# A change to a kernel

A Trainium2 kernel in Tile for eight cores. Each change is traced through the code before it is run; then its result is given, and at the end why.

## The inputs

From the reference program:

~~~python
kernel_name = 'mk_cond_resid_d2_seqx_r8_b22b8f'
~~~

The reference program's inputs, by name, type and shape, before any split over the cores:

~~~text
x: bfloat16 [32, 128, 128]
fside_Bx1x1024x16_0: bfloat16 [32, 1, 128, 16]
cond_1024: bfloat16 [32, 128]
L0_cond_W: bfloat16 [128, 128]
L0_cond_fc_bias: bfloat16 [128]
L1_cond_gate_w: bfloat16 [384, 4]
L1_cond_gate_b: bfloat16 [4]
L1_cond_time_w: bfloat16 [128, 8]
L1_cond_time_b: bfloat16 [8]
L1_cond_ew1: bfloat16 [4, 128, 512]
L1_cond_eb1: bfloat16 [4, 512]
L1_cond_ew2: bfloat16 [4, 512, 128]
L1_cond_eb2: bfloat16 [4, 128]
L1_cond_sw1: bfloat16 [128, 512]
L1_cond_sb1: bfloat16 [512]
L1_cond_sw2: bfloat16 [512, 128]
L1_cond_sb2: bfloat16 [128]
~~~

## The kernel

This version passes the check below.

~~~python
import numpy as np
import ml_dtypes
import concourse.bass as bass
import concourse.tile as tile
from concourse import mybir
from concourse.libnrt import (
    PhysicalAddress,
    get_dma_mask_from_physical,
    logical_to_physical_core_id,
)
ACT = mybir.ActivationFunctionType
OP = mybir.AluOpType
AX = mybir.AxisListType
ENG = mybir.EngineType
BF = mybir.dt.bfloat16
F32 = mybir.dt.float32
U32 = mybir.dt.uint32
B = 4
L = 128
D = 128
E = 4
H = 512
NC = 4
R = 16
T = B * L
LH = 42
WB = H + 128
NFULL, NHP, NWP = 128.0, 86.0, 86.0
NEG = -1.0e9
WARM = 10
def input_shard_spec():
    core = ("core_a", "core_b", "hbm")
    return {
        "x": (core, None, None),
        "fside_Bx1x1024x16_0": (core, None, None, None),
        "cond_1024": (core, None),
    }
def _small_constants():
    c = np.zeros((128, 8), np.float32)
    for b in range(B):
        c[b * R : (b + 1) * R, b] = 1.0 / (128.0 * 16.0)
        c[64 + b, b] = 1.0
    c[68, 0:4] = 1.0
    c[0:3, 4:8] = 1.0
    c[1, 4 + 1] = 0.0
    c[0, 4 + 2] = 0.0
    return c.astype(ml_dtypes.bfloat16)
def _big_constants():
    c = np.zeros((128, 640), np.float32)
    v = c[:, 0:512].reshape(128, NC, L)
    for k in range(NC):
        v[k, k, :] = 1.0
    v[32, :, LH : 2 * LH] = 1.0
    v[64, :, 0:LH] = 1.0
    c[0, 512 : 512 + LH] = 1.0
    c[1, 512 + LH : 512 + 2 * LH] = 1.0
    c[2, 512 + 2 * LH : 640] = 1.0
    return c.astype(ml_dtypes.bfloat16)
def kernel(tc: tile.TileContext, ins: dict, outs: list) -> None:
    nc = tc.nc
    out = outs[0]
    x, fs, cond = ins["x"], ins["fside_Bx1x1024x16_0"], ins["cond_1024"]
    g = lambda n: ins["L1_cond_" + n]
    cs_d = nc.inline_tensor(_small_constants(), name="consts_small")
    cb_d = nc.inline_tensor(_big_constants(), name="consts_big")
    gat = [nc.dram_tensor(f"gather{b}", [8, L * D], BF) for b in range(B)]
    with (
        tc.sbuf_pool(name="w", bufs=1) as wp,
        tc.psum_pool(name="ps", bufs=1) as pp,
    ):
        def S(shape, dt, name):
            return wp.tile(shape, dt, name=name)
        def P(shape, dt, name, tag="big"):
            return pp.tile(shape, dt, name=name, tag=tag, bufs={"big": 5, "a": 2, "small": 1}[tag])
        x_sb = S([128, 4, 128], BF, "x_sb")
        v_sb = S([128, 128], BF, "v_sb")
        w_sb = S([128, 128], BF, "w_sb")
        ident = S([128, 128], BF, "ident")
        warm = S([128, 512], BF, "warm")
        lh_aug = S([128, 128], BF, "lh_aug")
        rh_aug = S([128, B, L], BF, "rh_aug")
        cs = S([128, 8], BF, "cs")
        cb = S([128, 640], BF, "cb")
        condT = S([128, B], BF, "condT")
        sw1 = S([128, H], BF, "sw1")
        sb1b = S([128, NC], BF, "sb1b")
        ew1 = S([128, E, WB], BF, "ew1")
        ew2 = S([128, E, WB], BF, "ew2")
        sw2 = S([128, NC, D], BF, "sw2")
        sb2x = S([128, D], BF, "sb2x")
        gw = S([128, 3, E], BF, "gw")
        gb = S([128, E], BF, "gb")
        tw = S([128, 2 * E], BF, "tw")
        tb = S([128, 2 * E], BF, "tb")
        ones = S([128, 128], F32, "ones")
        z8 = S([128, B, 8], F32, "z8")
        with tc.manual_schedule(engines={ENG.PE, ENG.Activation, ENG.DVE, ENG.Pool, ENG.SP}):
            nc.vector.memset(warm[:], 0.0)
            nc.vector.memset(v_sb[:], 0.0)
            nc.vector.memset(lh_aug[:], 0.0)
            nc.vector.memset(rh_aug[64:128, :, :], 0.0)
            nc.gpsimd.memset(ident[:], 1.0)
            nc.gpsimd.affine_select(out=ident[:], in_=ident[:], pattern=[[-1, 128]], compare_op=OP.is_equal,
                                    fill=0.0, base=0, channel_multiplier=1)
            nc.vector.memset(ones[:], 1.0)
            nc.vector.memset(z8[:], -3.0e38)
            dg = S([128, 1], F32, "dg")
            nc.scalar.activation(dg[:], warm[:, 0:1], ACT.Gelu)
            nc.sync.dma_start(out=x_sb[:], in_=x[:, :, :].flatten().rearrange("(p j i) -> p j i", p=128, j=4))
            nc.sync.dma_start(out=v_sb[:, 0:64].rearrange("i (b r) -> i b r", b=B), in_=fs[:, 0, :, :].rearrange("b i r -> i b r"))
            nc.sync.dma_start(out=w_sb[:], in_=ins["L0_cond_W"][:, :])
            nc.sync.dma_start(out=lh_aug[64:68, :], in_=cond[:, :])
            nc.sync.dma_start(out=sw1[:], in_=g("sw1")[:, :])
            nc.sync.dma_start(out=gw[:], in_=g("gate_w")[:, :].rearrange("(c p) e -> p c e", p=128))
            nc.scalar.dma_start(out=cs[:], in_=cs_d[:, :])
            nc.sync.dma_start(out=ew1[:, :, 0:H], in_=g("ew1")[:, :, :].rearrange("e d h -> d e h"))
            nc.sync.dma_start(out=sw2[:], in_=g("sw2")[:, :].rearrange("(p c) d -> p c d", c=NC))
            nc.sync.dma_start(out=cb[:], in_=cb_d[:, :])
            nc.sync.dma_start(out=ew2[:, :, 0:H].rearrange("p e (c d) -> p e c d", c=NC), in_=g("ew2")[:, :, :].rearrange("e (p c) d -> p e c d", c=NC))
            nc.gpsimd.dma_start(out=lh_aug[68:69, :], in_=ins["L0_cond_fc_bias"][:].unsqueeze(0))
            nc.gpsimd.dma_start(out=condT[:], in_=cond[:, :].rearrange("b d -> d b"), allow_slow_non_contiguous=True)
            nc.gpsimd.dma_start(out=tw[:], in_=g("time_w")[:, :])
            nc.gpsimd.dma_start(out=sb1b[:], in_=g("sb1")[:].rearrange("(p c) -> p c", c=NC))
            nc.gpsimd.dma_start(out=tb[:], in_=g("time_b")[:].unsqueeze(0).to_broadcast([128, 2 * E]))
            nc.gpsimd.dma_start(out=gb[:], in_=g("gate_b")[:].unsqueeze(0).to_broadcast([128, E]))
            nc.gpsimd.memset(ew1[:, :, H:WB], 0.0)
            nc.gpsimd.memset(ew1[32:33, 1, H:WB], NEG)
            nc.gpsimd.memset(ew1[64:65, 2, H:WB], NEG)
            for e in range(E):
                nc.gpsimd.dma_start(out=ew1[0:NC, e, H:WB], in_=g("eb1")[e, :].rearrange("(p c) -> c p", c=NC), allow_slow_non_contiguous=True)
            nc.gpsimd.memset(sb2x[:], 0.0)
            nc.gpsimd.dma_start(out=sb2x[0:3, :], in_=g("sb2")[:].unsqueeze(0).to_broadcast([3, D]))
            nc.gpsimd.memset(ew2[:, :, H:WB], 0.0)
            nc.gpsimd.dma_start(out=ew2[0:3, :, H:WB], in_=g("eb2")[:, :].unsqueeze(0).to_broadcast([3, E, D]))
            wm_ps = P([128, 512], F32, "wm_ps", "a")
            for _ in range(WARM):
                nc.tensor.matmul(wm_ps[:], warm[:, 0:128], warm[:], start=True, stop=True)
            xT = S([128, T], BF, "xT")
            xTv = xT[:].rearrange("i (p j) -> i j p", j=4)
            xp = [P([128, 2, 128], BF, f"xp{h}") for h in range(2)]
            for j in range(4):
                nc.tensor.transpose(xp[j // 2][:, j % 2, :], x_sb[:, j, :], ident[:])
            nc.vector.tensor_copy(xTv[:, 0:2, :], xp[0][:])
            nc.scalar.copy(xTv[:, 2:4, :], xp[1][:])
            sm_ps = P([128, 256], BF, "sm_ps", "small")
            nc.tensor.transpose(sm_ps[:, 0:128], v_sb[:], ident[:])
            nc.tensor.transpose(sm_ps[:, 128:256], w_sb[:], ident[:])
            wT = S([128, 128], BF, "wT")
            nc.scalar.copy(lh_aug[0:64, :], sm_ps[0:64, 0:128])
            nc.scalar.copy(wT[:], sm_ps[:, 128:256])
            nc.gpsimd.tensor_copy(rh_aug[64:96, :, :], cs[64:96, 0:4].unsqueeze(2).to_broadcast([32, B, L]))
            x1T = S([128, T], BF, "x1T")
            rhf = rh_aug[:].rearrange("q b l -> q (b l)")
            zps, yps = [], []
            for h in range(2):
                z1_ps = P([128, 2, L], F32, f"z1_ps{h}")
                nc.tensor.matmul(z1_ps[:].rearrange("q b l -> q (b l)"), v_sb[:], xT[:, h * 256:(h + 1) * 256], start=True, stop=True)
                zps.append(z1_ps)
            for h in range(2):
                nc.vector.tensor_tensor(rh_aug[0:64, 2 * h:2 * h + 2, :], zps[h][0:64, :, :],
                                        cs[0:64, 2 * h:2 * h + 2].unsqueeze(2).to_broadcast([64, 2, L]), OP.mult)
            for h in range(2):
                y_ps = P([128, 256], F32, f"y_ps{h}")
                nc.tensor.matmul(y_ps[:], wT[:], xT[:, h * 256:(h + 1) * 256], start=True, stop=False)
                yps.append(y_ps)
            sig = S([128, B], F32, "sig")
            nc.scalar.activation(sig[:], condT[:], ACT.Tanh, scale=0.5)
            for h in range(2):
                sl = slice(h * 256, (h + 1) * 256)
                nc.tensor.matmul(yps[h][:], lh_aug[:], rhf[:, sl], start=False, stop=True)
            for h in range(2):
                sl = slice(h * 256, (h + 1) * 256)
                gl = wp.tile([128, 256], BF, name="gl", bufs=2)
                nc.scalar.activation(gl[:], yps[h][:], ACT.Gelu)
                if h == 0:
                    silu = S([128, B], F32, "silu")
                    nc.vector.scalar_tensor_tensor(silu[:], sig[:], 1.0, condT[:], OP.add, OP.mult)
                    pm = S([128, B, 2 * E], F32, "pm")
                    nc.vector.scalar_tensor_tensor(pm[:], silu[:].unsqueeze(2).to_broadcast([128, B, 2 * E]), 0.5,
                                                   tw[:].unsqueeze(1).to_broadcast([128, B, 2 * E]), OP.mult, OP.mult)
                    G = S([128, 3, E], F32, "G")
                    ga = S([128, E], F32, "ga")
                    nc.vector.tensor_scalar(ga[:], gw[:, 0, :], 1.0 / NFULL, None, OP.mult)
                    nc.vector.scalar_tensor_tensor(G[:, 0, :], gw[:, 1, :], 1.0 / NHP, ga[:], OP.mult, OP.add)
                    nc.vector.scalar_tensor_tensor(G[:, 1, :], gw[:, 2, :], 1.0 / NWP, ga[:], OP.mult, OP.add)
                    nc.vector.scalar_tensor_tensor(G[:, 2, :], gw[:, 2, :], 1.0 / NWP, G[:, 0, :], OP.mult, OP.add)
                    mod_ps = P([128, B, 2 * E], F32, "mod_ps", "small")
                    nc.tensor.matmul(mod_ps[:].rearrange("p b e -> p (b e)"), ones[:], pm[:].rearrange("p b e -> p (b e)"), start=True, stop=True)
                nc.vector.tensor_tensor(x1T[:, sl], gl[:], xT[:, sl], OP.add)
            x1b = x1T[:].rearrange("d (b l) -> d b l", b=B)
            segs = S([128, B, 3], F32, "segs")
            for h in range(2):
                bs = slice(2 * h, 2 * h + 2)
                nc.vector.tensor_reduce(segs[:, bs, 0:2], x1b[:, bs, 0:2 * LH].rearrange("d b (s l) -> d b s l", s=2), AX.X, OP.add)
                nc.vector.tensor_reduce(segs[:, bs, 2], x1b[:, bs, 2 * LH:L], AX.X, OP.add)
            pg = S([128, 3, B, E], F32, "pg")
            nc.vector.tensor_tensor(pg[:], segs[:].rearrange("d b s -> d s b").unsqueeze(3).to_broadcast([128, 3, B, E]),
                                    G[:].unsqueeze(2).to_broadcast([128, 3, B, E]), OP.mult)
            sc1 = S([128, B, E], F32, "sc1")
            nc.vector.scalar_tensor_tensor(sc1[:], mod_ps[:, :, 0:4], 1.0, tb[:, 0:4].unsqueeze(1).to_broadcast([128, B, E]), OP.add, OP.add)
            sh1 = S([128, B, E], F32, "sh1")
            nc.vector.tensor_tensor(sh1[:], mod_ps[:, :, 4:8], tb[:, 4:8].unsqueeze(1).to_broadcast([128, B, E]), OP.add)
            sft = S([128, B, E], F32, "sft")
            nc.vector.tensor_tensor(sft[:], sc1[:], gb[:].unsqueeze(1).to_broadcast([128, B, E]), OP.mult)
            nc.vector.tensor_tensor(sft[:], sft[:], sh1[:], OP.add)
            sb1 = S([128, NC], F32, "sb1")
            nc.gpsimd.tensor_copy(sb1[:], sb1b[:])
            hs = S([128, NC, T], BF, "hs")
            sw1v = sw1[:].rearrange("d (p c) -> d c p", c=NC)
            def shared1(c):
                h_ps = P([128, T], F32, "h_ps")
                nc.tensor.matmul(h_ps[:], sw1v[:, c, :], x1T[:], start=True, stop=True)
                return h_ps
            def shared_act(c, h_ps):
                nc.scalar.activation(hs[:, c, :], h_ps[:], ACT.Gelu_apprx_tanh, bias=sb1[:, c:c + 1])
            hps = [shared1(0), shared1(1)]
            shared_act(0, hps[0])
            lg_ps = P([128, B, E], F32, "lg_ps", "small")
            for s in range(3):
                nc.tensor.matmul(lg_ps[:].rearrange("p b e -> p (b e)"), ones[:], pg[:, s, :, :].rearrange("p b e -> p (b e)"),
                                 start=(s == 0), stop=(s == 2))
            hps += [shared1(2), shared1(3)]
            shared_act(1, hps[1])
            zt = S([128, B, E], F32, "zt")
            nc.vector.tensor_tensor(zt[:], lg_ps[:], sc1[:], OP.mult)
            nc.vector.tensor_tensor(z8[:, :, 0:4], zt[:], sft[:], OP.add)
            vmax = S([128, B, 8], F32, "vmax")
            idx = [S([128, 8], U32, f"idx{b}") for b in range(B)]
            for b in range(B):
                nc.vector.max(vmax[:, b, :], z8[:, b, :])
            for b in range(B):
                nc.vector.max_index(idx[b][:], vmax[:, b, :], z8[:, b, :])
            df = S([128, B, E], F32, "df")
            nc.vector.tensor_tensor(df[:], vmax[:, :, 0:4], vmax[:, :, 0:1].to_broadcast([128, B, E]), OP.subtract)
            th = S([128, B, E], F32, "th")
            nc.scalar.activation(th[:], df[:], ACT.Tanh, scale=0.5)
            shared_act(2, hps[2])
            shared_act(3, hps[3])
            a_ps = [P([128, 2, D], F32, f"a_ps{i}", "a") for i in range(2)]
            def acc(b):
                return a_ps[b % 2][:, b // 2, :]
            def residual():
                for b in range(B):
                    nc.tensor.matmul(acc(b), x1T[:, b * L:(b + 1) * L], ident[:], start=(b < 2), stop=False, skip_group_check=True)
                    nc.tensor.matmul(acc(b), cb[:, 512:640], sb2x[:], start=False, stop=False, skip_group_check=True)
            def shared2(c):
                for b in range(B):
                    nc.tensor.matmul(acc(b), hs[:, c, b * L:(b + 1) * L], sw2[:, c, :], start=False, stop=False, skip_group_check=True)
            why = "max_index over four gate logits followed by -3e38 padding: the top two are below four"
            ew1f = ew1[:].rearrange("d e h -> d (e h)")
            ew2f = ew2[:].rearrange("p e c -> p (e c)")
            regs = {}
            w1s, w2s, hp = {}, {}, {}
            def fetch1(b):
                _, vals = nc.values_load_multi_w_load_instructions(
                    idx[b][0:1, 0:2], engines={ENG.DVE}, min_val=0, max_val=3, skip_runtime_bounds_check_because=why)
                for k in range(2):
                    off = nc.vector.snap(vals[k] * WB)
                    regs[b, k] = off
                    w1s[b, k] = S([128, WB], BF, f"w1s{b}{k}")
                    nc.vector.tensor_copy(w1s[b, k][:], ew1f[:, bass.ds(off, WB)])
            def fetch2(b, wk):
                for k in range(2):
                    w2s[b, k] = S([128, WB], BF, f"w2s{b}{k}")
                    nc.vector.tensor_scalar(w2s[b, k][:], ew2f[:, bass.ds(regs[b, k], WB)], wk[:, b, k:k + 1], None, OP.mult)
            def up(b, k):
                p_ps = P([128, NC, L], F32, "p_ps")
                wv = w1s[b, k][:, 0:H].rearrange("d (p c) -> d c p", c=NC)
                nc.tensor.matmul(p_ps[:].rearrange("p c l -> p (c l)"), w1s[b, k][:, H:WB], cb[:, 0:512], start=True, stop=False, skip_group_check=True)
                for c in range(NC):
                    nc.tensor.matmul(p_ps[:, c, :], wv[:, c, :], x1T[:, b * L:(b + 1) * L], start=False, stop=(c == NC - 1), skip_group_check=True)
                hp[b, k] = S([128, NC, L], BF, f"hp{b}{k}")
                nc.scalar.activation(hp[b, k][:], p_ps[:], ACT.Gelu_apprx_tanh)
            def down(b, k):
                nc.tensor.matmul(acc(b), cb[:, 512:640], w2s[b, k][:, H:WB], start=False, stop=False, skip_group_check=True)
                for c in range(NC):
                    nc.tensor.matmul(acc(b), hp[b, k][:, c, :], w2s[b, k][:, c * D:(c + 1) * D], start=False,
                                     stop=(k == 1 and c == NC - 1), skip_group_check=True)
            for b in range(2):
                fetch1(b)
            den = S([128, B, E], F32, "den")
            nc.vector.tensor_scalar(den[:], th[:], -1.0, 1.0, OP.mult, OP.add)
            nc.vector.reciprocal(den[:], den[:])
            ex = S([128, B, E], F32, "ex")
            nc.vector.scalar_tensor_tensor(ex[:], th[:], 1.0, den[:], OP.add, OP.mult)
            zs = S([128, B], F32, "zs")
            nc.vector.tensor_reduce(zs[:], ex[:], AX.X, OP.add)
            e12 = S([128, B], F32, "e12")
            nc.vector.tensor_tensor(e12[:], ex[:, :, 0], ex[:, :, 1], OP.add)
            fetch1(2)
            nc.vector.scalar_tensor_tensor(zs[:], zs[:], 1e-8, e12[:], OP.mult, OP.add)
            nc.vector.reciprocal(zs[:], zs[:])
            wk = S([128, B, 2], F32, "wk")
            nc.vector.tensor_tensor(wk[:], ex[:, :, 0:2], zs[:].unsqueeze(2).to_broadcast([128, B, 2]), OP.mult)
            fetch1(3)
            nc.gpsimd.tensor_tensor(ew2[0:3, :, H:WB], ew2[0:3, :, H:WB], cs[0:3, 4:8].unsqueeze(2).to_broadcast([3, E, D]), OP.mult)
            for b in range(B):
                fetch2(b, wk)
            o_sb = [S([128, D], BF, f"o_sb{b}") for b in range(B)]
            residual()
            shared2(0)
            up(0, 0)
            shared2(1)
            up(0, 1)
            shared2(2)
            up(1, 0)
            shared2(3)
            up(1, 1)
            down(0, 0)
            down(0, 1)
            nc.vector.tensor_copy(o_sb[0][:], acc(0))
            up(2, 0)
            up(2, 1)
            down(1, 0)
            down(1, 1)
            nc.vector.tensor_copy(o_sb[1][:], acc(1))
            up(3, 0)
            up(3, 1)
            down(2, 0)
            down(2, 1)
            nc.vector.tensor_copy(o_sb[2][:], acc(2))
            down(3, 0)
            down(3, 1)
            nc.vector.tensor_copy(o_sb[3][:], acc(3))
        phys_of = {n4: [logical_to_physical_core_id(lg, n4, trn_type="TRN2") for lg in range(128)] for n4 in (0, 1)}
        outv = out[:, :, :].rearrange("(r b) l d -> b r (l d)", b=B)
        with tc.collective(replica_groups=[list(range(8))], shared_outs=[t[:, :] for t in gat], sems=B) as cc:
            for arm in tc.SwitchCoreId([ENG.Pool, ENG.SP]):
                ph = phys_of[arm.node_id_4 & 1]
                rank = arm.logical % 8
                lg0 = arm.logical % 128
                root = ph[lg0 - rank]
                mask = lambda r: get_dma_mask_from_physical(ph[lg0 - rank + r], root)
                if rank == 0:
                    total = sum(mask(r).bit_count() for r in range(1, 8))
                    cc.wait_entry_barrier(synchronizes=[t[:, :] for t in gat])
                    for b in range(B):
                        nc.sync.dma_start(out=out[b, :, :], in_=o_sb[b][:])
                        cc.wait_inc(cc.sems[b], total, acquire=[gat[b][:, :]])
                        nc.sync.dma_start(
                            out=outv[b, 1:8, :].rearrange("r (q e) -> q r e", q=16),
                            in_=gat[b][1:8, :].rearrange("r (q e) -> q r e", q=16))
                else:
                    pa = PhysicalAddress.from_phys(root)
                    for b in range(B):
                        cc.remote_dma(gat[b][rank, :].rearrange("(p e) -> p e", p=128), o_sb[b][:], remote_sem=cc.sems[b],
                                      pid=pa.pnc, routing_id=pa.rid, dma_engine_mask=mask(rank))
~~~

## The check

Each version is built for the chip and then run in the instruction-level simulator with its race detector on. The run must end, and the outputs must be finite and agree with the reference within bounds. A version can fail by a data race, a semaphore race, a deadlock, NaN or inf, wrong values, a read of memory that it has not written, or a refusal by the build. The simulator fills memory that was never written with NaN and refuses most reads of bytes that still belong to an earlier tile. Tile gives a tile its slot at its first write; tiles of one tag take their slots in the order in which the code first writes them, while other ready work may be reordered; a deadlock over slots is found when the kernel is built.

## Change 1, to the kernel above

~~~diff
--- before.py
+++ after.py
@@ -27,7 +27,8 @@
 WB = H + 128
 NFULL, NHP, NWP = 128.0, 86.0, 86.0
 NEG = -1.0e9
-WARM = 10
+PAD = -1.0e38 / 128
+WARM = 6
 def input_shard_spec():
     core = ("core_a", "core_b", "hbm")
     return {
@@ -39,12 +40,16 @@
     c = np.zeros((128, 8), np.float32)
     for b in range(B):
         c[b * R : (b + 1) * R, b] = 1.0 / (128.0 * 16.0)
-        c[64 + b, b] = 1.0
-    c[68, 0:4] = 1.0
     c[0:3, 4:8] = 1.0
     c[1, 4 + 1] = 0.0
     c[0, 4 + 2] = 0.0
     return c.astype(ml_dtypes.bfloat16)
+def _batch_constants():
+    c = np.zeros((64, B, L), np.float32)
+    for b in range(B):
+        c[b, b, :] = 1.0
+    c[4] = 1.0
+    return c.reshape(64, B * L).astype(ml_dtypes.bfloat16)
 def _big_constants():
     c = np.zeros((128, 640), np.float32)
     v = c[:, 0:512].reshape(128, NC, L)
@@ -62,6 +67,7 @@
     x, fs, cond = ins["x"], ins["fside_Bx1x1024x16_0"], ins["cond_1024"]
     g = lambda n: ins["L1_cond_" + n]
     cs_d = nc.inline_tensor(_small_constants(), name="consts_small")
+    cr_d = nc.inline_tensor(_batch_constants(), name="consts_batch")
     cb_d = nc.inline_tensor(_big_constants(), name="consts_big")
     gat = [nc.dram_tensor(f"gather{b}", [8, L * D], BF) for b in range(B)]
     with (
@@ -81,57 +87,59 @@
         rh_aug = S([128, B, L], BF, "rh_aug")
         cs = S([128, 8], BF, "cs")
         cb = S([128, 640], BF, "cb")
-        condT = S([128, B], BF, "condT")
         sw1 = S([128, H], BF, "sw1")
-        sb1b = S([128, NC], BF, "sb1b")
+        sw2 = S([128, NC, D], BF, "sw2")
         ew1 = S([128, E, WB], BF, "ew1")
-        ew2 = S([128, E, WB], BF, "ew2")
-        sw2 = S([128, NC, D], BF, "sw2")
-        sb2x = S([128, D], BF, "sb2x")
+        ew2 = S([128, E, NC, D], BF, "ew2")
+        misc = S([128, D], BF, "misc")
+        eb2m = S([3, E, D], BF, "eb2m")
+        wb = S([128, B, D], BF, "wb")
         gw = S([128, 3, E], BF, "gw")
         gb = S([128, E], BF, "gb")
         tw = S([128, 2 * E], BF, "tw")
         tb = S([128, 2 * E], BF, "tb")
         ones = S([128, 128], F32, "ones")
-        z8 = S([128, B, 8], F32, "z8")
+        sft8 = S([128, B, 8], F32, "sft8")
+        pgs = S([128, B, 8], F32, "pgs")
+        rhf = rh_aug[:].rearrange("q b l -> q (b l)")
         with tc.manual_schedule(engines={ENG.PE, ENG.Activation, ENG.DVE, ENG.Pool, ENG.SP}):
             nc.vector.memset(warm[:], 0.0)
-            nc.vector.memset(v_sb[:], 0.0)
-            nc.vector.memset(lh_aug[:], 0.0)
-            nc.vector.memset(rh_aug[64:128, :, :], 0.0)
+            nc.vector.memset(v_sb[:, 64:128], 0.0)
+            nc.vector.memset(lh_aug[64:128, :], 0.0)
+            nc.vector.memset(ew1[:, :, H:WB], 0.0)
+            nc.vector.memset(ew1[32:33, 1, H:WB], NEG)
+            nc.vector.memset(ew1[64:65, 2, H:WB], NEG)
+            nc.vector.memset(misc[:], 0.0)
+            nc.vector.memset(cb[64:128, :], 0.0)
+            nc.vector.memset(ones[:], 1.0)
+            nc.vector.memset(sft8[:], PAD)
+            nc.vector.memset(pgs[:], 0.0)
+            nc.vector.memset(wb[:], 0.0)
             nc.gpsimd.memset(ident[:], 1.0)
             nc.gpsimd.affine_select(out=ident[:], in_=ident[:], pattern=[[-1, 128]], compare_op=OP.is_equal,
                                     fill=0.0, base=0, channel_multiplier=1)
-            nc.vector.memset(ones[:], 1.0)
-            nc.vector.memset(z8[:], -3.0e38)
-            dg = S([128, 1], F32, "dg")
-            nc.scalar.activation(dg[:], warm[:, 0:1], ACT.Gelu)
+            dg = S([128, 2], F32, "dg")
+            nc.scalar.activation(dg[:, 0:1], warm[:, 0:1], ACT.Gelu)
             nc.sync.dma_start(out=x_sb[:], in_=x[:, :, :].flatten().rearrange("(p j i) -> p j i", p=128, j=4))
             nc.sync.dma_start(out=v_sb[:, 0:64].rearrange("i (b r) -> i b r", b=B), in_=fs[:, 0, :, :].rearrange("b i r -> i b r"))
             nc.sync.dma_start(out=w_sb[:], in_=ins["L0_cond_W"][:, :])
             nc.sync.dma_start(out=lh_aug[64:68, :], in_=cond[:, :])
+            nc.sync.dma_start(out=cs[:], in_=cs_d[:, :])
+            nc.sync.dma_start(out=rhf[64:128, :], in_=cr_d[:, :])
+            nc.sync.dma_start(out=lh_aug[68:69, :], in_=ins["L0_cond_fc_bias"][:].unsqueeze(0))
             nc.sync.dma_start(out=sw1[:], in_=g("sw1")[:, :])
-            nc.sync.dma_start(out=gw[:], in_=g("gate_w")[:, :].rearrange("(c p) e -> p c e", p=128))
-            nc.scalar.dma_start(out=cs[:], in_=cs_d[:, :])
             nc.sync.dma_start(out=ew1[:, :, 0:H], in_=g("ew1")[:, :, :].rearrange("e d h -> d e h"))
-            nc.sync.dma_start(out=sw2[:], in_=g("sw2")[:, :].rearrange("(p c) d -> p c d", c=NC))
-            nc.sync.dma_start(out=cb[:], in_=cb_d[:, :])
-            nc.sync.dma_start(out=ew2[:, :, 0:H].rearrange("p e (c d) -> p e c d", c=NC), in_=g("ew2")[:, :, :].rearrange("e (p c) d -> p e c d", c=NC))
-            nc.gpsimd.dma_start(out=lh_aug[68:69, :], in_=ins["L0_cond_fc_bias"][:].unsqueeze(0))
-            nc.gpsimd.dma_start(out=condT[:], in_=cond[:, :].rearrange("b d -> d b"), allow_slow_non_contiguous=True)
+            nc.sync.dma_start(out=sw2[:], in_=g("sw2")[:, :].rearrange("(c p) d -> p c d", c=NC))
+            nc.sync.dma_start(out=cb[0:65, :], in_=cb_d[0:65, :])
+            nc.sync.dma_start(out=ew2[:], in_=g("ew2")[:, :, :].rearrange("e (c p) d -> p e c d", c=NC))
             nc.gpsimd.dma_start(out=tw[:], in_=g("time_w")[:, :])
-            nc.gpsimd.dma_start(out=sb1b[:], in_=g("sb1")[:].rearrange("(p c) -> p c", c=NC))
+            nc.gpsimd.dma_start(out=gw[:], in_=g("gate_w")[:, :].rearrange("(c p) e -> p c e", p=128))
             nc.gpsimd.dma_start(out=tb[:], in_=g("time_b")[:].unsqueeze(0).to_broadcast([128, 2 * E]))
             nc.gpsimd.dma_start(out=gb[:], in_=g("gate_b")[:].unsqueeze(0).to_broadcast([128, E]))
-            nc.gpsimd.memset(ew1[:, :, H:WB], 0.0)
-            nc.gpsimd.memset(ew1[32:33, 1, H:WB], NEG)
-            nc.gpsimd.memset(ew1[64:65, 2, H:WB], NEG)
-            for e in range(E):
-                nc.gpsimd.dma_start(out=ew1[0:NC, e, H:WB], in_=g("eb1")[e, :].rearrange("(p c) -> c p", c=NC), allow_slow_non_contiguous=True)
-            nc.gpsimd.memset(sb2x[:], 0.0)
-            nc.gpsimd.dma_start(out=sb2x[0:3, :], in_=g("sb2")[:].unsqueeze(0).to_broadcast([3, D]))
-            nc.gpsimd.memset(ew2[:, :, H:WB], 0.0)
-            nc.gpsimd.dma_start(out=ew2[0:3, :, H:WB], in_=g("eb2")[:, :].unsqueeze(0).to_broadcast([3, E, D]))
+            nc.gpsimd.dma_start(out=misc[32:36, :], in_=g("sb1")[:].rearrange("(c p) -> c p", c=NC))
+            nc.gpsimd.dma_start(out=ew1[0:NC, :, H:WB], in_=g("eb1")[:, :].rearrange("e (c p) -> c e p", c=NC))
+            nc.gpsimd.dma_start(out=misc[0:3, :], in_=g("sb2")[:].unsqueeze(0).to_broadcast([3, D]))
+            nc.gpsimd.dma_start(out=eb2m[:], in_=g("eb2")[:, :].unsqueeze(0).to_broadcast([3, E, D]))
             wm_ps = P([128, 512], F32, "wm_ps", "a")
             for _ in range(WARM):
                 nc.tensor.matmul(wm_ps[:], warm[:, 0:128], warm[:], start=True, stop=True)
@@ -142,15 +150,17 @@
                 nc.tensor.transpose(xp[j // 2][:, j % 2, :], x_sb[:, j, :], ident[:])
             nc.vector.tensor_copy(xTv[:, 0:2, :], xp[0][:])
             nc.scalar.copy(xTv[:, 2:4, :], xp[1][:])
-            sm_ps = P([128, 256], BF, "sm_ps", "small")
+            sm_ps = P([128, 256], BF, "sm_ps", "a")
             nc.tensor.transpose(sm_ps[:, 0:128], v_sb[:], ident[:])
             nc.tensor.transpose(sm_ps[:, 128:256], w_sb[:], ident[:])
             wT = S([128, 128], BF, "wT")
             nc.scalar.copy(lh_aug[0:64, :], sm_ps[0:64, 0:128])
             nc.scalar.copy(wT[:], sm_ps[:, 128:256])
-            nc.gpsimd.tensor_copy(rh_aug[64:96, :, :], cs[64:96, 0:4].unsqueeze(2).to_broadcast([32, B, L]))
             x1T = S([128, T], BF, "x1T")
-            rhf = rh_aug[:].rearrange("q b l -> q (b l)")
+            sp = P([128, 128], F32, "sp", "small")
+            condT, sb1T = sp[:, 0:4], sp[:, 4:8]
+            mod_ps = sp[:, 8:8 + 8 * B].rearrange("p (b e) -> p b e", b=B)
+            lg_ps = sp[:, 40:40 + 8 * B]
             zps, yps = [], []
             for h in range(2):
                 z1_ps = P([128, 2, L], F32, f"z1_ps{h}")
@@ -163,78 +173,80 @@
                 y_ps = P([128, 256], F32, f"y_ps{h}")
                 nc.tensor.matmul(y_ps[:], wT[:], xT[:, h * 256:(h + 1) * 256], start=True, stop=False)
                 yps.append(y_ps)
+            nc.tensor.matmul(condT, lh_aug[:], ident[:, 64:68], start=True, stop=True)
             sig = S([128, B], F32, "sig")
-            nc.scalar.activation(sig[:], condT[:], ACT.Tanh, scale=0.5)
+            nc.scalar.activation(sig[:], condT, ACT.Tanh, scale=0.5)
             for h in range(2):
                 sl = slice(h * 256, (h + 1) * 256)
                 nc.tensor.matmul(yps[h][:], lh_aug[:], rhf[:, sl], start=False, stop=True)
+            gl = []
+            for h in range(2):
+                gl.append(S([128, 256], BF, f"gl{h}"))
+                nc.scalar.activation(gl[h][:], yps[h][:], ACT.Gelu)
+            nc.scalar.activation(dg[:, 1:2], warm[:, 0:1], ACT.Gelu_apprx_tanh)
+            silu = S([128, B], F32, "silu")
+            nc.vector.scalar_tensor_tensor(silu[:], sig[:], 1.0, condT, OP.add, OP.mult)
+            pm = S([128, B, 2 * E], F32, "pm")
+            nc.vector.scalar_tensor_tensor(pm[:], silu[:].unsqueeze(2).to_broadcast([128, B, 2 * E]), 0.5,
+                                           tw[:].unsqueeze(1).to_broadcast([128, B, 2 * E]), OP.mult, OP.mult)
+            nc.tensor.matmul(mod_ps.rearrange("p b e -> p (b e)"), ones[:], pm[:].rearrange("p b e -> p (b e)"), start=True, stop=True)
+            G = S([128, E, 3], F32, "G")
+            ga = S([128, E], F32, "ga")
+            nc.vector.tensor_scalar(ga[:], gw[:, 0, :], 1.0 / NFULL, None, OP.mult)
+            nc.vector.scalar_tensor_tensor(G[:, :, 0], gw[:, 1, :], 1.0 / NHP, ga[:], OP.mult, OP.add)
+            nc.vector.scalar_tensor_tensor(G[:, :, 1], gw[:, 2, :], 1.0 / NWP, ga[:], OP.mult, OP.add)
+            nc.vector.scalar_tensor_tensor(G[:, :, 2], gw[:, 2, :], 1.0 / NWP, G[:, :, 0], OP.mult, OP.add)
             for h in range(2):
                 sl = slice(h * 256, (h + 1) * 256)
-                gl = wp.tile([128, 256], BF, name="gl", bufs=2)
-                nc.scalar.activation(gl[:], yps[h][:], ACT.Gelu)
-                if h == 0:
-                    silu = S([128, B], F32, "silu")
-                    nc.vector.scalar_tensor_tensor(silu[:], sig[:], 1.0, condT[:], OP.add, OP.mult)
-                    pm = S([128, B, 2 * E], F32, "pm")
-                    nc.vector.scalar_tensor_tensor(pm[:], silu[:].unsqueeze(2).to_broadcast([128, B, 2 * E]), 0.5,
-                                                   tw[:].unsqueeze(1).to_broadcast([128, B, 2 * E]), OP.mult, OP.mult)
-                    G = S([128, 3, E], F32, "G")
-                    ga = S([128, E], F32, "ga")
-                    nc.vector.tensor_scalar(ga[:], gw[:, 0, :], 1.0 / NFULL, None, OP.mult)
-                    nc.vector.scalar_tensor_tensor(G[:, 0, :], gw[:, 1, :], 1.0 / NHP, ga[:], OP.mult, OP.add)
-                    nc.vector.scalar_tensor_tensor(G[:, 1, :], gw[:, 2, :], 1.0 / NWP, ga[:], OP.mult, OP.add)
-                    nc.vector.scalar_tensor_tensor(G[:, 2, :], gw[:, 2, :], 1.0 / NWP, G[:, 0, :], OP.mult, OP.add)
-                    mod_ps = P([128, B, 2 * E], F32, "mod_ps", "small")
-                    nc.tensor.matmul(mod_ps[:].rearrange("p b e -> p (b e)"), ones[:], pm[:].rearrange("p b e -> p (b e)"), start=True, stop=True)
-                nc.vector.tensor_tensor(x1T[:, sl], gl[:], xT[:, sl], OP.add)
+                nc.vector.tensor_tensor(x1T[:, sl], gl[h][:], xT[:, sl], OP.add)
             x1b = x1T[:].rearrange("d (b l) -> d b l", b=B)
-            segs = S([128, B, 3], F32, "segs")
-            for h in range(2):
-                bs = slice(2 * h, 2 * h + 2)
-                nc.vector.tensor_reduce(segs[:, bs, 0:2], x1b[:, bs, 0:2 * LH].rearrange("d b (s l) -> d b s l", s=2), AX.X, OP.add)
-                nc.vector.tensor_reduce(segs[:, bs, 2], x1b[:, bs, 2 * LH:L], AX.X, OP.add)
-            pg = S([128, 3, B, E], F32, "pg")
-            nc.vector.tensor_tensor(pg[:], segs[:].rearrange("d b s -> d s b").unsqueeze(3).to_broadcast([128, 3, B, E]),
-                                    G[:].unsqueeze(2).to_broadcast([128, 3, B, E]), OP.mult)
             sc1 = S([128, B, E], F32, "sc1")
             nc.vector.scalar_tensor_tensor(sc1[:], mod_ps[:, :, 0:4], 1.0, tb[:, 0:4].unsqueeze(1).to_broadcast([128, B, E]), OP.add, OP.add)
             sh1 = S([128, B, E], F32, "sh1")
             nc.vector.tensor_tensor(sh1[:], mod_ps[:, :, 4:8], tb[:, 4:8].unsqueeze(1).to_broadcast([128, B, E]), OP.add)
-            sft = S([128, B, E], F32, "sft")
-            nc.vector.tensor_tensor(sft[:], sc1[:], gb[:].unsqueeze(1).to_broadcast([128, B, E]), OP.mult)
-            nc.vector.tensor_tensor(sft[:], sft[:], sh1[:], OP.add)
+            segs = S([128, B, 3], F32, "segs")
+            for h in range(2):
+                bs = slice(2 * h, 2 * h + 2)
+                nc.vector.tensor_reduce(segs[:, bs, 0:2], x1b[:, bs, 0:2 * LH].rearrange("d b (s l) -> d b s l", s=2), AX.X, OP.add)
+                nc.vector.tensor_reduce(segs[:, bs, 2], x1b[:, bs, 2 * LH:L], AX.X, OP.add)
+                if h == 0:
+                    Gs = S([128, B, E, 3], F32, "Gs")
+                    nc.vector.tensor_tensor(Gs[:], G[:].unsqueeze(1).to_broadcast([128, B, E, 3]),
+                                            sc1[:].unsqueeze(3).to_broadcast([128, B, E, 3]), OP.mult)
+                    gbs = S([128, B, E], F32, "gbs")
+                    nc.vector.scalar_tensor_tensor(gbs[:], sc1[:], 1.0 / 128, gb[:].unsqueeze(1).to_broadcast([128, B, E]), OP.mult, OP.mult)
+            pg = S([128, B, E, 3], F32, "pg")
+            nc.vector.tensor_tensor(pg[:], segs[:].unsqueeze(2).to_broadcast([128, B, E, 3]), Gs[:], OP.mult)
+            nc.vector.scalar_tensor_tensor(sft8[:, :, 0:4], sh1[:], 1.0 / 128, gbs[:], OP.mult, OP.add)
+            nc.vector.tensor_reduce(pgs[:, :, 0:4], pg[:], AX.X, OP.add)
+            nc.tensor.matmul(sb1T, misc[:], ident[:, 32:36], start=True, stop=True)
             sb1 = S([128, NC], F32, "sb1")
-            nc.gpsimd.tensor_copy(sb1[:], sb1b[:])
+            nc.scalar.copy(sb1[:], sb1T)
             hs = S([128, NC, T], BF, "hs")
-            sw1v = sw1[:].rearrange("d (p c) -> d c p", c=NC)
             def shared1(c):
                 h_ps = P([128, T], F32, "h_ps")
-                nc.tensor.matmul(h_ps[:], sw1v[:, c, :], x1T[:], start=True, stop=True)
+                nc.tensor.matmul(h_ps[:], sw1[:, c * 128:(c + 1) * 128], x1T[:], start=True, stop=True)
                 return h_ps
             def shared_act(c, h_ps):
                 nc.scalar.activation(hs[:, c, :], h_ps[:], ACT.Gelu_apprx_tanh, bias=sb1[:, c:c + 1])
-            hps = [shared1(0), shared1(1)]
-            shared_act(0, hps[0])
-            lg_ps = P([128, B, E], F32, "lg_ps", "small")
-            for s in range(3):
-                nc.tensor.matmul(lg_ps[:].rearrange("p b e -> p (b e)"), ones[:], pg[:, s, :, :].rearrange("p b e -> p (b e)"),
-                                 start=(s == 0), stop=(s == 2))
-            hps += [shared1(2), shared1(3)]
-            shared_act(1, hps[1])
-            zt = S([128, B, E], F32, "zt")
-            nc.vector.tensor_tensor(zt[:], lg_ps[:], sc1[:], OP.mult)
-            nc.vector.tensor_tensor(z8[:, :, 0:4], zt[:], sft[:], OP.add)
+            hps = [shared1(0), shared1(1), shared1(2)]
+            nc.tensor.matmul(lg_ps, ones[:], sft8[:].rearrange("p b e -> p (b e)"), start=True, stop=False)
+            nc.tensor.matmul(lg_ps, ones[:], pgs[:].rearrange("p b e -> p (b e)"), start=False, stop=True)
+            hps.append(shared1(3))
+            for c in range(3):
+                shared_act(c, hps[c])
+            z8 = S([128, B, 8], F32, "z8")
+            nc.vector.tensor_copy(z8[:].rearrange("p b e -> p (b e)"), lg_ps)
             vmax = S([128, B, 8], F32, "vmax")
-            idx = [S([128, 8], U32, f"idx{b}") for b in range(B)]
+            idx = S([128, B, 8], U32, "idx")
             for b in range(B):
                 nc.vector.max(vmax[:, b, :], z8[:, b, :])
             for b in range(B):
-                nc.vector.max_index(idx[b][:], vmax[:, b, :], z8[:, b, :])
+                nc.vector.max_index(idx[:, b, :], vmax[:, b, :], z8[:, b, :])
             df = S([128, B, E], F32, "df")
             nc.vector.tensor_tensor(df[:], vmax[:, :, 0:4], vmax[:, :, 0:1].to_broadcast([128, B, E]), OP.subtract)
             th = S([128, B, E], F32, "th")
             nc.scalar.activation(th[:], df[:], ACT.Tanh, scale=0.5)
-            shared_act(2, hps[2])
             shared_act(3, hps[3])
             a_ps = [P([128, 2, D], F32, f"a_ps{i}", "a") for i in range(2)]
             def acc(b):
@@ -242,86 +254,100 @@
             def residual():
                 for b in range(B):
                     nc.tensor.matmul(acc(b), x1T[:, b * L:(b + 1) * L], ident[:], start=(b < 2), stop=False, skip_group_check=True)
-                    nc.tensor.matmul(acc(b), cb[:, 512:640], sb2x[:], start=False, stop=False, skip_group_check=True)
             def shared2(c):
                 for b in range(B):
                     nc.tensor.matmul(acc(b), hs[:, c, b * L:(b + 1) * L], sw2[:, c, :], start=False, stop=False, skip_group_check=True)
-            why = "max_index over four gate logits followed by -3e38 padding: the top two are below four"
+            why = "max_index over four gate logits followed by -1e38 padding: the top two are below four"
             ew1f = ew1[:].rearrange("d e h -> d (e h)")
-            ew2f = ew2[:].rearrange("p e c -> p (e c)")
-            regs = {}
+            ew2f = ew2[:].rearrange("p e c d -> p (e c d)")
+            eb2f = eb2m[:].rearrange("s e d -> s (e d)")
             w1s, w2s, hp = {}, {}, {}
-            def fetch1(b):
+            wk = S([128, B, 2], F32, "wk")
+            def load_index(eng):
                 _, vals = nc.values_load_multi_w_load_instructions(
-                    idx[b][0:1, 0:2], engines={ENG.DVE}, min_val=0, max_val=3, skip_runtime_bounds_check_because=why)
-                for k in range(2):
-                    off = nc.vector.snap(vals[k] * WB)
-                    regs[b, k] = off
-                    w1s[b, k] = S([128, WB], BF, f"w1s{b}{k}")
-                    nc.vector.tensor_copy(w1s[b, k][:], ew1f[:, bass.ds(off, WB)])
-            def fetch2(b, wk):
-                for k in range(2):
-                    w2s[b, k] = S([128, WB], BF, f"w2s{b}{k}")
-                    nc.vector.tensor_scalar(w2s[b, k][:], ew2f[:, bass.ds(regs[b, k], WB)], wk[:, b, k:k + 1], None, OP.mult)
+                    idx[0:1, :, 0:2], engines={eng}, min_val=0, max_val=3, skip_runtime_bounds_check_because=why)
+                return {(b, k): vals[2 * b + k] for b in range(B) for k in range(2)}
+            def fetch1(b, k):
+                w1s[b, k] = S([128, WB], BF, f"w1s{b}{k}")
+                nc.vector.tensor_copy(w1s[b, k][:], ew1f[:, bass.ds(ev[b, k] * WB, WB)])
+            def fetch2(b, k):
+                w2s[b, k] = S([128, H], BF, f"w2s{b}{k}")
+                nc.vector.tensor_scalar(w2s[b, k][:], ew2f[:, bass.ds(ev[b, k] * H, H)], wk[:, b, k:k + 1], None, OP.mult)
+            def bias2(b):
+                t = S([3, D], F32, f"bias2_{b}")
+                nc.gpsimd.scalar_tensor_tensor(t[:], eb2f[:, bass.ds(pv[b, 0] * D, D)], wk[0:3, b, 0:1], misc[0:3, :], OP.mult, OP.add)
+                nc.gpsimd.scalar_tensor_tensor(wb[0:3, b, :], eb2f[:, bass.ds(pv[b, 1] * D, D)], wk[0:3, b, 1:2], t[:], OP.mult, OP.add)
             def up(b, k):
                 p_ps = P([128, NC, L], F32, "p_ps")
-                wv = w1s[b, k][:, 0:H].rearrange("d (p c) -> d c p", c=NC)
                 nc.tensor.matmul(p_ps[:].rearrange("p c l -> p (c l)"), w1s[b, k][:, H:WB], cb[:, 0:512], start=True, stop=False, skip_group_check=True)
                 for c in range(NC):
-                    nc.tensor.matmul(p_ps[:, c, :], wv[:, c, :], x1T[:, b * L:(b + 1) * L], start=False, stop=(c == NC - 1), skip_group_check=True)
+                    nc.tensor.matmul(p_ps[:, c, :], w1s[b, k][:, c * 128:(c + 1) * 128], x1T[:, b * L:(b + 1) * L], start=False, stop=(c == NC - 1), skip_group_check=True)
                 hp[b, k] = S([128, NC, L], BF, f"hp{b}{k}")
                 nc.scalar.activation(hp[b, k][:], p_ps[:], ACT.Gelu_apprx_tanh)
             def down(b, k):
-                nc.tensor.matmul(acc(b), cb[:, 512:640], w2s[b, k][:, H:WB], start=False, stop=False, skip_group_check=True)
+                if k == 0:
+                    nc.tensor.matmul(acc(b), cb[:, 512:640], wb[:, b, :], start=False, stop=False, skip_group_check=True)
                 for c in range(NC):
                     nc.tensor.matmul(acc(b), hp[b, k][:, c, :], w2s[b, k][:, c * D:(c + 1) * D], start=False,
                                      stop=(k == 1 and c == NC - 1), skip_group_check=True)
-            for b in range(2):
-                fetch1(b)
+            nc.gpsimd.tensor_tensor(eb2m[:], eb2m[:], cs[0:3, 4:8].unsqueeze(2).to_broadcast([3, E, D]), OP.mult)
+            ev = load_index(ENG.DVE)
+            pv = load_index(ENG.Pool)
+            fetch1(0, 0)
             den = S([128, B, E], F32, "den")
             nc.vector.tensor_scalar(den[:], th[:], -1.0, 1.0, OP.mult, OP.add)
+            fetch1(0, 1)
             nc.vector.reciprocal(den[:], den[:])
+            fetch1(1, 0)
             ex = S([128, B, E], F32, "ex")
             nc.vector.scalar_tensor_tensor(ex[:], th[:], 1.0, den[:], OP.add, OP.mult)
+            fetch1(1, 1)
             zs = S([128, B], F32, "zs")
             nc.vector.tensor_reduce(zs[:], ex[:], AX.X, OP.add)
             e12 = S([128, B], F32, "e12")
             nc.vector.tensor_tensor(e12[:], ex[:, :, 0], ex[:, :, 1], OP.add)
-            fetch1(2)
+            fetch1(2, 0)
             nc.vector.scalar_tensor_tensor(zs[:], zs[:], 1e-8, e12[:], OP.mult, OP.add)
+            fetch1(2, 1)
             nc.vector.reciprocal(zs[:], zs[:])
-            wk = S([128, B, 2], F32, "wk")
+            fetch1(3, 0)
             nc.vector.tensor_tensor(wk[:], ex[:, :, 0:2], zs[:].unsqueeze(2).to_broadcast([128, B, 2]), OP.mult)
-            fetch1(3)
-            nc.gpsimd.tensor_tensor(ew2[0:3, :, H:WB], ew2[0:3, :, H:WB], cs[0:3, 4:8].unsqueeze(2).to_broadcast([3, E, D]), OP.mult)
-            for b in range(B):
-                fetch2(b, wk)
+            fetch1(3, 1)
+            for b in range(B):
+                for k in range(2):
+                    fetch2(b, k)
+            for b in range(B):
+                bias2(b)
             o_sb = [S([128, D], BF, f"o_sb{b}") for b in range(B)]
+            def finish(b):
+                nc.vector.tensor_copy(o_sb[b][:], acc(b))
             residual()
             shared2(0)
+            shared2(1)
             up(0, 0)
-            shared2(1)
+            shared2(2)
             up(0, 1)
-            shared2(2)
+            shared2(3)
             up(1, 0)
-            shared2(3)
             up(1, 1)
             down(0, 0)
             down(0, 1)
-            nc.vector.tensor_copy(o_sb[0][:], acc(0))
+            finish(0)
             up(2, 0)
+            down(1, 0)
             up(2, 1)
-            down(1, 0)
             down(1, 1)
-            nc.vector.tensor_copy(o_sb[1][:], acc(1))
+            finish(1)
             up(3, 0)
+            down(2, 0)
             up(3, 1)
-            down(2, 0)
             down(2, 1)
-            nc.vector.tensor_copy(o_sb[2][:], acc(2))
+            finish(2)
             down(3, 0)
             down(3, 1)
-            nc.vector.tensor_copy(o_sb[3][:], acc(3))
+            finish(3)
+            for b in range(B):
+                nc.scalar.dma_start(out=out[b, :, :], in_=o_sb[b][:])
         phys_of = {n4: [logical_to_physical_core_id(lg, n4, trn_type="TRN2") for lg in range(128)] for n4 in (0, 1)}
         outv = out[:, :, :].rearrange("(r b) l d -> b r (l d)", b=B)
         with tc.collective(replica_groups=[list(range(8))], shared_outs=[t[:, :] for t in gat], sems=B) as cc:
@@ -335,7 +361,6 @@
                     total = sum(mask(r).bit_count() for r in range(1, 8))
                     cc.wait_entry_barrier(synchronizes=[t[:, :] for t in gat])
                     for b in range(B):
-                        nc.sync.dma_start(out=out[b, :, :], in_=o_sb[b][:])
                         cc.wait_inc(cc.sems[b], total, acquire=[gat[b][:, :]])
                         nc.sync.dma_start(
                             out=outv[b, 1:8, :].rearrange("r (q e) -> q r e", q=16),
~~~

### Trace

1. Hunks in order.
 - Constants: `PAD`, `WARM = 6`; `cs` loses rows 64 to 68; new `_batch_constants` (64 x 512).
 - Tiles: `condT` and `sb1b` leave SBUF; `ew2` becomes [128, 4, 4, 128]; `misc`, `eb2m`, `wb`, `sft8`, `pgs` are new.
 - Memsets move from Pool to DVE and some shrink; several DMAs change queue; the hidden layout turns from `(p c)` to `(c p)`.
 - PSUM: `sm_ps` joins tag `a`; one tile `sp` holds `condT`, `sb1T`, `mod_ps` and `lg_ps`.
 - Gate: `sc1` and `sft` are folded in before the cross-partition sum.
 - Indices: one `idx` tile, loaded on DVE and Pool. Expert bias: `bias2` on Pool.
 - PE order changes; `out[b]` is written by every core from the ACT queue.

2. Are all bytes of the shrunk memsets covered? `v_sb` has columns 0:64 from `fs` and 64:128 from memset. `lh_aug` rows 64:128 are zeroed, then 64:68 and 68 get DMAs, and rows 0:64 come from `sm_ps`. `rhf[64:128]` is filled whole by a 64-row DMA; rows 0:64 come from the two multiplies. `cb[64:128]` is zeroed and then `cb[0:65]` loaded, so row 64 ends as the constant and rows 65 to 127 as zero. `wb`, `misc`, `pgs` and `sft8` are zeroed or padded whole first. No gap appears.

3. Do the batch rows agree? Row b of the constant lands on partition 64+b, paired with `cond[b]`; `c[4] = 1.0` lands on 68, paired with the bias row. That reproduces the old `cs[64:96]` copy.

4. Do the identity matmuls transpose correctly? `matmul(condT, lh_aug[:], ident[:, 64:68])` gives out[m, n] = lh_aug[64+n, m] = cond[n, m]. `misc` with `ident[:, 32:36]` gives out[m, n] = misc[32+n, m] = sb1[128n+m]. All 128 rows of both operands are finite, so zero weights bring no NaN. Each sum has one nonzero term of bf16, so it is exact.

5. Is the hidden order consistent everywhere? Chunk c now means hidden 128c+p: `sw1[:, c*128:(c+1)*128]`, sb1 column c, `sw2` by `(c p)`. For experts: `w1s[:, c*128...]`, eb1 row c on partition c against `cb` row c, which is one only in chunk c, and `ew2` by `(c p)`. Every member changed. The mask rows 32 and 64 stay with experts 1 and 2, and the eb1 DMA covers partitions 0 to 3 only.

6. Can several groups share the `sp` bank? Per the Trainium skill's PSUM page, a start clears the bits of the whole bank but keeps the data. The PE order is condT (start and stop), mod (start and stop), sb1T (start and stop), then `lg_ps` start followed directly by its `start=False` partner. Only lg accumulates, and no start falls between its two matmuls, so the second adds. Data of condT stays readable; `silu` reads it before mod can run, because mod needs `pm`.

7. Could the bank collide? ACT reads condT and sb1T, DVE reads condT, mod_ps and lg_ps, PE writes between them. All are one tile `sp`, and Tile serializes same-bank pairs of different engines within a tensor. VectorE has at most one PSUM input in each: `silu` has `condT`, `sc1` and `sh1` have `mod_ps`. Serializing cannot cycle: sb1T waits for sc1 and sh1, which wait for mod and stand behind the x1T adds on DVE, and the matmuls that these need come before sb1T on PE.

8. Slots. Banks are 5 + 2 + 1 = 8. Tag `a`: wm_ps, sm_ps, a_ps0, a_ps1; wm_ps is done after six matmuls and sm_ps after two ACT copies. Tag `big`: xp0, xp1, z0, z1, y0 fill five; y1 takes over xp0 after its copy; h0 to h3 follow xp1, z0, z1, y0; p00 follows y1, p01 follows h0, p20 follows h3. y0 is released by `gl[0]`, ACT work ahead of the shared activations. On ACT, `th` precedes `shared_act(3)`; `th` needs z8, which needs lg, which PE issues before `shared1(3)`. No cycle.

9. Is the gate algebra the same? Formerly z = (sum over d of segs·G)·sc1 + sc1·gb + sh1. sc1, sh1 and gb are equal on all partitions, since mod comes from an all-ones matmul. Now ones·pgs gives the sum of segs·G·sc1, and ones·sft8 gives 128·(sh1 + sc1·gb)/128. Equal up to fp32 rounding. Padding sums 128 times −7.8e35 to −1e38, finite, and `pgs` adds zero there. `df` uses only four top values, the four real logits.

10. Index loads: `idx[0:1, :, 0:2]` is [1, 4, 2]; `vals[2 * b + k]` runs 0 to 7, b outer. b=0,k=0 gives 0; b=2,k=1 gives 5; b=3,k=1 gives 7. Whether the loader accepts a strided view of two free dims rests on a builder line not printed. Offsets: 3·640+640 = 2560 in `ew1f`, 3·512+512 = 2048 in `ew2f`, 3·128+128 = 512 in `eb2f`; all end exactly at the edge.

11. `bias2` on Pool: operands are SBUF only, three partitions starting at 0. `t` = eb2·wk0 + sb2, then wb = eb2·wk1 + t. The masking of `eb2m` comes earlier on Pool. Core 0 alone serves partitions 0 to 2, so no crossing between Q7 cores. The skill does not list `scalar_tensor_tensor` for GpSimd, and does not forbid it. `down(b, 0)` adds `wb` once; the old per-expert bias and the `sb2x` term are both contained in it. `wk` is written before `fetch2` and `bias2` in the code.

12. Accumulators: `residual` starts b=0 and b=1, each clearing one bank; b=2 and b=3 overwrite clear columns. `down(1, 0)` between `up(2, 0)` and `up(2, 1)` needs hp10, issued earlier on ACT. `finish(0)` precedes `down(2, 0)`, ordered by bank tracking. DVE issues all fetches before `finish(0)`, with no wait on PE `down` among them.

13. Output: rows 0 to 3 go out from ACT, each after its `finish`; the gather writes rows 4r+b with r from 1, so at least 4. Disjoint. Other ranks write their own `out`, while their results leave through `remote_dma`. The remote increments and `total` are unchanged, and the removed SP store carried no semaphore of `cc`.

14. Weighing: no certain fault was met. The remaining doubts are build acceptance of the Pool `scalar_tensor_tensor` and the strided index load. The riskiest new access is the shared `sp` bank, closed by the adjacent `lg_ps` pair with `start=True` then `start=False`. The forecast is a pass, with refusal by the build as the next possibility.

Verdict before the run: it passes the check (chance of passing: 76 in 100).

### Result

The version was refused by the build.

~~~text
ValueError: I-352: Engine Pool is invalid for TensorScalarPtr instruction. Must be DVE. A scalar_tensor_tensor runs only on the Vector engine (DVE), and the compiler refuses the program. Use nc.vector.scalar_tensor_tensor
~~~

## Trying a fix

Steps 11 and 14 left the build's acceptance open. The message refuses engine Pool for a TensorScalarPtr instruction and says that a scalar_tensor_tensor runs only on DVE. The change added two such calls, both in `bias2`: `nc.gpsimd.scalar_tensor_tensor(t[:], ...)` and the one that writes `wb[0:3, b, :]`. Every other scalar_tensor_tensor in the kernel is already on `nc.vector`. A repair that keeps both calls has to put them on the vector engine, and with them their offsets: `pv` holds values loaded for Pool, while `ev` holds the same eight indices for DVE. The offsets therefore become `ev[b, k] * D`, and the Pool load has no reader left and goes. The folded bias and its single matmul in `down(b, 0)` stay. The named replacement is preferred to rebuilding the sum from other Pool instructions.

~~~diff
--- before.py
+++ after.py
@@ -276,6 +276,6 @@
             def bias2(b):
                 t = S([3, D], F32, f"bias2_{b}")
-                nc.gpsimd.scalar_tensor_tensor(t[:], eb2f[:, bass.ds(pv[b, 0] * D, D)], wk[0:3, b, 0:1], misc[0:3, :], OP.mult, OP.add)
-                nc.gpsimd.scalar_tensor_tensor(wb[0:3, b, :], eb2f[:, bass.ds(pv[b, 1] * D, D)], wk[0:3, b, 1:2], t[:], OP.mult, OP.add)
+                nc.vector.scalar_tensor_tensor(t[:], eb2f[:, bass.ds(ev[b, 0] * D, D)], wk[0:3, b, 0:1], misc[0:3, :], OP.mult, OP.add)
+                nc.vector.scalar_tensor_tensor(wb[0:3, b, :], eb2f[:, bass.ds(ev[b, 1] * D, D)], wk[0:3, b, 1:2], t[:], OP.mult, OP.add)
             def up(b, k):
                 p_ps = P([128, NC, L], F32, "p_ps")
@@ -293,5 +293,4 @@
             nc.gpsimd.tensor_tensor(eb2m[:], eb2m[:], cs[0:3, 4:8].unsqueeze(2).to_broadcast([3, E, D]), OP.mult)
             ev = load_index(ENG.DVE)
-            pv = load_index(ENG.Pool)
             fetch1(0, 0)
             den = S([128, B, E], F32, "den")
~~~

No scalar_tensor_tensor is left on Pool. All operands of the moved calls lie in SBUF from partition 0, and `wk`, `misc` and the masked `eb2m` are written earlier in the code, so no cycle arises. The added risk is register use on DVE, which now forms a third product from each index. A fault that the refusal hid, in later lines or in the values, is the larger doubt; a pass is more likely. Chance of passing: 77 in 100.

The patched version passed the check.

The run confirms that moving both `bias2` calls and their offsets to DVE cures the fault for the check; the patched version was not run on a chip. No order beyond the data's own is added by hand, but the sums now take their turn in DVE's queue. Given up are the bias work on Pool beside DVE and the Pool index load. Only the two `bias2` lines needed mending.

## Why change 1 failed

The rule comes from the build's message: this fused instruction belongs to the Vector engine alone, whatever its shapes, offsets or contents. Before the change, every such call was on `nc.vector`, and Pool's arithmetic between tensors was one plain `nc.gpsimd.tensor_tensor`, the masking multiply. The second expert bias was scaled inside `fetch2` on DVE, so Pool needed neither a pointer scalar nor an index.

On a chip. The build refuses this version, so no program exists and nothing reaches a chip.

The trace in hindsight. Step 11 went wrong. It reached the right lines and then took "does not forbid it" as if that were permission. The printed code gave cause for doubt: every earlier `scalar_tensor_tensor` is on `nc.vector`, and Pool had run no instruction with a pointer scalar. Step 14 kept the point only as a remaining doubt and named the `sp` bank as the riskiest access instead. The exact rule had to be known; the printed code does not prove it.

Step 8's count of the `big` slots holds. The strided index load that step 10 left open stands on DVE in the patched version, which passed; the Pool load was removed.

To carry over. A `scalar_tensor_tensor` runs only on the Vector engine. When a change puts any instruction on an engine where the kernel had not run it, check that the instruction is allowed on that engine before its operands, and leave the point open if nothing states it.
